# A change to a kernel

A Trainium2 kernel in raw Bass. Each change is traced through the code before it is run; then its result is given, and at the end why.

## The inputs

From the reference program:

~~~python
kernel_name = 'mk_adaln_attn_ffn_d1_seqx_r4_40bc87'
~~~

The reference program's inputs, by name, type and shape:

~~~text
x: float32 [64, 64, 1024]
cond_128: float32 [64, 128]
fside_S_0: float32 [64]
L0_cond_W0: float32 [128, 128]
L0_cond_b0: float32 [128]
L0_cond_W1: float32 [128, 128]
L0_cond_b1: float32 [128]
L0_cond_W2: float32 [128, 8]
L0_cond_b2: float32 [8]
L0_cond_weight: float32 [8, 64, 64, 1]
L0_cond_bias_k: float32 [8, 64]
L0_attn_Wq: float32 [1024, 32, 32]
L0_attn_bq: float32 [32, 32]
L0_attn_Wk: float32 [1024, 32, 1]
L0_attn_bk: float32 [32, 1]
L0_attn_Wv: float32 [1024, 32, 1]
L0_attn_bv: float32 [32, 1]
L0_cond2_weight: float32 [64, 16, 9]
L0_cond2_c_weight: float32 [64, 128]
L0_ffn_packed_weight: uint8 [512, 1024]
L0_ffn_scale: float32 []
L0_ffn_zero_point: float32 []
L0_ffn_bias: float32 [1024]
~~~

## The kernel

This version passes the check below. Parts that the changes do not touch are left out, as marked.

~~~python
import concourse.bass as bass
from concourse import mybir
from contextlib import ExitStack
F32 = mybir.dt.float32
F32R = mybir.dt.float32r
I32 = mybir.dt.int32
U8 = mybir.dt.uint8
ALU = mybir.AluOpType
ACT = mybir.ActivationFunctionType
AX = mybir.AxisListType
P = 128
B, S, D = 64, 64, 1024
DH, NH = 32, 32
KE = 8
R = D // P
G, CG = 4, 16
TAPS, PAD = 9, 4
UB = 4
TU = 2
UT = UB * S
NU = B // UB
NT = NU * TU
SLOTS = 16
W3 = 3 * DH
MW = P + 1
HALF = D // 2
ZLIM = 1000.0
NX = 5
AT = {}
NCOLS = 0
for _name, _n in (("cond", B), ("w0", P), ("w1", P), ("w2", KE), ("b0", 1), ("b1", 1), ("cbias", G), ("part", 1),
                  ("scale", 1), ("zero", 1), ("b2", KE), ("ffnb", R), ("mixb", P), ("brow", W3)):
    AT[_name] = slice(NCOLS, NCOLS + _n)
    NCOLS += _n
def block_program(nc, xt_in, xc_in, cols, mix_w, wq, wvk, conv_w, ctx_w, packed_t, out):
    ctx = ExitStack()
    with ctx:
        def sb(name, shape, dt=F32):
            return ctx.enter_context(nc.sbuf_tensor(name, shape, dt))
        def ps(name):
            return ctx.enter_context(nc.psum_tensor(name, [P, 512], F32))
        def sem(name):
            return ctx.enter_context(nc.semaphore(name))
        xt = sb("xt", [P, NX, R, UT])
        xc = sb("xc", [P, 2, UB, G, MW])
        c_hi = sb("c_hi", [P, UB, G, MW], F32R)
        c_lo = sb("c_lo", [P, UB, G, MW], F32R)
        w3 = sb("w3", [P, R, W3])
        z_sb = sb("z_sb", [P, 2, TU, W3])
        qkv_bias = sb("qkv_bias", [P, TU, W3])
        prob = sb("prob", [P, TU, DH, DH])
        k_sb = sb("k_sb", [P, TU, DH])
# ... lines 53 to 65 left out
        cw = sb("cw", [P, 2, G, P])
        cw_hi = sb("cw_hi", [P, 2, G, P], F32R)
        cw_lo = sb("cw_lo", [P, 2, G, P], F32R)
        mix_t = sb("mix_t", [P, NT, S])
        packed = sb("packed", [P, R, HALF], U8)
        low4 = sb("low4", [P, R, HALF], U8)
        ctx_sb = sb("ctx_sb", [P, G, P])
# ... lines 73 to 75 left out
        ones = sb("ones", [P, P])
        cols_sb = sb("cols_sb", [P, NCOLS])
        cond_sb, w0_sb, w1_sb, w2_sb, b0_sb, b1_sb, cbias_sb, part_sb, sc, zero, b2_all, ffnb, mixb_all, brow_all = (
            cols_sb[:, at] for at in AT.values())
# ... lines 80 to 88 left out
        u_bias = sb("u_bias", [P, G, B])
# ... lines 90 to 93 left out
        wq_home = [xt[:, 1 + c, :, :].rearrange("p r t -> p (r t)") for c in range(4)]
        mixw = prob[:, 0, :, :].rearrange("p d e -> p (d e)")
        mixw_hi = c_hi[:, :, :, :].rearrange("p n g m -> p (n g m)")[:, 0:D]
        mixw_r = c_lo[:, :, :, :].rearrange("p n g m -> p (n g m)")[:, 0:2 * D].rearrange("p (s h i) -> p s h i", h=2, i=S)
        p_f = [ps("p_f0"), ps("p_f1")]
        p_conv = [ps("p_conv0"), ps("p_conv1")]
        p_ut = [ps("p_ut0"), ps("p_ut1")]
        p_sm = [ps("p_sm0"), ps("p_sm1")]
        p_mixed = p_ut + p_f
        def qkv(a):
            return p_sm[a % 2][:, 0:TU * W3].rearrange("p (t w) -> p t w", t=TU)
        def z_ps(a, t):
            return p_sm[a % 2][:, (TU + t) * W3:(TU + t + 1) * W3]
        def top(a):
            return p_sm[a % 2][:, TU * W3:TU * W3 + TU * DH].rearrange("p (t d) -> p t d", t=TU)
        def num(a):
            return p_sm[a % 2][:, TU * W3 + TU * DH:TU * W3 + 2 * TU * DH].rearrange("p (t d) -> p t d", t=TU)
        def col3(a):
            return p_sm[a % 2][:, 4 * W3:5 * W3]
        def o_tr(a):
            return p_sm[a % 2][:, 0:UT]
        o_dram = nc.dram_tensor("o_dram", [NU, UT, DH], F32).ap()
        s_small = sem("s_small")
        s_mw = sem("s_mw")
        s_wq = [sem(f"s_wq{i}") for i in range(4)]
        s_wvk = sem("s_wvk")
        s_cw = sem("s_cw")
        s_ctx = sem("s_ctx")
        s_pk = sem("s_pk")
# ... lines 123 to 132 left out
        s_pe0 = sem("s_pe0")
        s_act0 = sem("s_act0")
        s_mwh = sem("s_mwh")
        s_mwr = sem("s_mwr")
        s_att = sem("s_att")
        s_mixb = sem("s_mixb")
        s_b3 = sem("s_b3")
        s_mixed = sem("s_mixed")
        s_mixt = sem("s_mixt")
        s_w3 = sem("s_w3")
        s_col = sem("s_col")
        s_colc = sem("s_colc")
        s_zp = sem("s_zp")
        s_flag = sem("s_flag")
        s_rest = sem("s_rest")
        s_nib = sem("s_nib")
# ... lines 149 to 151 left out
        s_z = sem("s_z")
        s_zc = sem("s_zc")
        s_mix = sem("s_mix")
# ... lines 155 to 167 left out
        s_otc = sem("s_otc")
        s_x1 = sem("s_x1")
        s_add = sem("s_add")
        s_ch = sem("s_ch")
        s_cl = sem("s_cl")
        s_conv = sem("s_conv")
# ... lines 174 to 180 left out
        def ut_view(t, b, g):
            return t[:, b % 2, :, :].rearrange("p r (n g c) -> p g n r c", n=UB, g=G)[:, g, :, :, :]
        NI = NU + 3
        Z_SLOT = (1, 6)
        CONV_SLOT = (3, 5, 8, 10)
        UT_SLOT = (7, 9, 11, 12)
        MIX_SLOT = 13
        OT_SLOT = 14
        @block.sync
        def _(eng):
            def load_x(u):
                if u >= NX:
                    eng.wait_ge(s_out[u % NX], 32 * (u // NX))
                eng.dma_start(xt[:, u % NX, :, :], xt_in[u]).then_inc(s_x[u % NX], 16)
            def load_c(u):
                if u >= 2:
                    eng.wait_ge(s_cl, G * (u - 1))
                eng.dma_start(xc[:, u % 2, :, :, :], xc_in[u]).then_inc(s_xc[u % 2], 16)
            def store(d, h):
                eng.wait_ge(s_res, 4 * d + 2 * h + 2)
                eng.dma_start(out[d, :, 4 * h:4 * h + 4, :], xt[:, d % NX, 4 * h:4 * h + 4, :]).then_inc(s_out[d % NX], 16)
            def save_o(a, t):
                eng.wait_ge(s_o, TU * a + t + 1)
                eng.dma_start(o_dram[a, t * P:(t + 1) * P, :], o_sb[:, t, :]).then_inc(s_ow, 16)
            def spread_o(a):
                eng.wait_ge(s_ow, 32 * (a + 1))
                if a >= 2:
                    eng.wait_ge(s_add, 3 * G * (a - 1))
                for r in range(R):
                    eng.dma_start(o_c[r * CG:(r + 1) * CG, a % 2, :, :, :].rearrange("c n g d -> c (n g) d"),
                                  o_dram[a].rearrange("(k c) d -> c k d", c=CG)).then_inc(s_oc[a % 2], 16)
            eng.dma_start(cols_sb[:, :], cols).then_inc(s_small, 16)
            eng.dma_start(mixw, mix_w).then_inc(s_mw, 16)
            for c in range(4):
                eng.dma_start(wq_home[c], wq[:, 2 * c:2 * c + 2, :]).then_inc(s_wq[c], 16)
                if c == 1:
                    load_x(0)
            eng.dma_start(packed[:, :, :], packed_t).then_inc(s_pk, 16)
            eng.wait_ge(s_w3, 1)
            load_x(1)
            load_c(0)
            for u in range(2, NX):
                eng.wait_ge(s_w3, u)
                load_x(u)
                if u == 2:
                    load_c(1)
            for i in range(NI):
                a, d = i, i - 2
                if 0 <= d - 1 < NU:
                    store(d - 1, 1)
                if NX <= i + 2 < NU:
                    load_x(i + 2)
                if a < NU:
                    save_o(a, 0)
                if 2 <= i + 1 < NU:
                    load_c(i + 1)
                if a < NU:
                    save_o(a, 1)
                    spread_o(a)
                if 0 <= d < NU:
                    store(d, 0)
            for k in range(NX):
                eng.wait_ge(s_out[k], 32 * len(range(k, NU, NX)))
        @block.gpsimd
        def _(eng):
            eng.memset(att_r[:, :, :].bitcast(F32), 0.0).then_inc(s_zero, 1)
            eng.memset(ident[:, :], 0.0).then_inc(s_ident, 1)
            eng.wait_ge(s_ident, 1)
            eng.affine_select(out=ident[:, :], in_=ident[:, :], compare_op=ALU.not_equal, fill=1.0,
                              base=0, pattern=[[-1, P]], channel_multiplier=1).then_inc(s_ident, 1)
            eng.memset(ones[:, :], 1.0).then_inc(s_ones, 1)
            eng.wait_ge(s_cw, 16)
            eng.wait_ge(s_mixb, 2)
            eng.tensor_copy(cw_hi[:, :, :, :], cw[:, :, :, :]).then_inc(s_cwh, 1)
            eng.wait_ge(s_cwh, 1)
            eng.tensor_tensor(cw_lo[:, :, :, :], cw[:, :, :, :], cw_hi[:, :, :, :].bitcast(F32), ALU.subtract).then_inc(s_cwl, 1)
            def add_o(b, g):
                x4 = xc[:, b % 2, :, g, 1:MW].rearrange("p n (d j) -> p n d j", j=4)
                x0 = xc[:, b % 2, :, g, 0:P].rearrange("p n (d j) -> p n d j", j=4)
                o = o_c[:, b % 2, :, g, :]
                if g == 0:
                    eng.wait_ge(s_xc[b % 2], 16 * (b // 2 + 1))
                    eng.wait_ge(s_oc[b % 2], 16 * R * (b // 2 + 1))
                else:
                    eng.wait_ge(s_add, 3 * (G * b + g))
                eng.tensor_tensor(x4[:, :, :, 0:3], x4[:, :, :, 0:3], o.unsqueeze(3).broadcast_to([P, UB, DH, 3]), ALU.add).then_inc(s_add, 1)
                eng.tensor_tensor(x4[0:64, :, :, 3], x4[0:64, :, :, 3], o[0:64], ALU.add).then_inc(s_add, 1)
                eng.wait_ge(s_add, 3 * (G * b + g) + 1)
                eng.tensor_tensor(x0[64:P, :, :, 0], x0[64:P, :, :, 0], o[64:P], ALU.add).then_inc(s_add, 1)
            def c_low(b, g):
                eng.wait_ge(s_add, 3 * (G * b + min(g + 2, G)))
                eng.wait_ge(s_ch, G * b + g + 1)
                if b:
                    eng.wait_ge(s_conv, G * (b - 1) + g + 1)
                eng.tensor_tensor(c_lo[:, :, g, :], xc[:, b % 2, :, g, :], c_hi[:, :, g, :].bitcast(F32), ALU.subtract).then_inc(s_cl, 1)
            def residual(b, h):
                if h == 0:
                    eng.wait_ge(s_otc, b + 1)
                    eng.wait_ge(s_z, b + 1)
                x4 = xt[:, b % NX, 4 * h:4 * h + 4, :]
                eng.tensor_tensor(x4, x4, o_t[:, :].unsqueeze(1).broadcast_to([P, 4, UT]), ALU.add).then_inc(s_x1, 1)
            for b in range(NU):
                add_o(b, 0)
                add_o(b, 1)
                c_low(b, 0)
                add_o(b, 2)
                c_low(b, 1)
                add_o(b, 3)
                c_low(b, 2)
                c_low(b, 3)
                residual(b, 0)
                residual(b, 1)
        @block.scalar
        def _(eng):
            eng.dma_start(w3[:, :, DH:W3], wvk).then_inc(s_wvk, 16)
            eng.dma_start(cw[:, :, :, :], conv_w).then_inc(s_cw, 16)
            eng.dma_start(ctx_sb[:, :, :], ctx_w).then_inc(s_ctx, 16)
            for n, bias in enumerate((b0_sb, b1_sb)):
                eng.wait_ge(s_pe0, n + 1)
                eng.activation(h_sb[:, n, :], p_sm[0][:, 64 * n:64 * n + 64], ACT.Gelu, bias=bias).then_inc(s_act0, 1)
            eng.wait_ge(s_att, 3)
            eng.activation(att[:, 1, :], att[:, 0, :], ACT.Exp, accum_out=att_s[:, 2:3]).then_inc(s_act0, 1)
            for m in range(8):
                eng.wait_ge(s_mixed, m + 1)
                for h in range(2):
                    rows = slice(h * S, h * S + S)
                    eng.activation(mix_t[rows, :, 8 * m:8 * m + 8].rearrange("p t s -> p s t"),
                                   p_mixed[m % 4][rows, :].rearrange("p (s b) -> p s b", b=B)[:, :, h::2], ACT.Copy).then_inc(s_mixt, 1)
            def convert_weights(half):
                eng.wait_ge(s_nib, half + 1)
                eng.activation(w_ffn[:, :, :, :].rearrange("p r (q e) m -> p (r q) e m", e=2)[:, :, half, :],
                               (low4, packed)[half][:, :, :].rearrange("p r (q m) -> p (r q) m", m=P), ACT.Identity, bias=zp[:, 4:5]).then_inc(s_wf, 1)
            convert_weights(0)
            eng.wait_ge(s_col, 1)
            eng.activation(col3(0), col3(1), ACT.Copy).then_inc(s_colc, 1)
            def z_copy(a):
                eng.wait_ge(s_z, a + 1)
                if a >= 2:
                    eng.wait_ge(s_mix, a - 1)
                if a == 0:
                    for t in range(TU):
                        ins = eng.activation(z_sb[:, 0, t, :], p_conv[t][:, 0:W3], ACT.Copy)
                    ins.then_inc(s_zc, 1)
                else:
                    eng.activation(z_sb[:, a % 2, :, :].rearrange("p t w -> p (t w)"), p_sm[a % 2][:, TU * W3:2 * TU * W3], ACT.Copy).then_inc(s_zc, 1)
            def exp(a, t):
                eng.wait_ge(s_sub, TU * a + t + 1)
                flat = prob[:, t, :, :].rearrange("p d e -> p (d e)")
                eng.activation(flat, flat, ACT.Exp, scale=float(DH) ** -0.5).then_inc(s_exp, 1)
            def c_high(b, g):
                eng.wait_ge(s_add, 3 * (G * b + g + 1))
                if b:
                    eng.wait_ge(s_conv, G * (b - 1) + g + 1)
                eng.activation(c_hi[:, :, g, :], xc[:, b % 2, :, g, :], ACT.Copy).then_inc(s_ch, 1)
            def u_copy(b, g):
                eng.wait_ge(s_conv, G * b + g + 1)
                if G * b + g >= 2:
                    eng.wait_ge(s_ut, G * b + g - 1)
                if b == 0 and g == 0:
                    eng.wait_ge(s_ub, 1)
                for n in range(UB):
                    ins = eng.activation(u_sb[:, g % 2, n * P:(n + 1) * P], p_conv[g % 2][:, n * P:(n + 1) * P], ACT.Identity,
                                         bias=u_bias[:, g, UB * b + n:UB * b + n + 1], scale=sc)
                ins.then_inc(s_u, 1)
            def u_high(b, g):
                eng.wait_ge(s_ut, G * b + g + 1)
                if b >= 2:
                    eng.wait_ge(s_f, 4 * (b - 1))
                eng.activation(ut_view(u_hi, b, g), p_ut[g % 2][:, :].rearrange("p (n r c) -> p n r c", n=UB, r=R), ACT.Copy).then_inc(s_uh, 1)
            def o_repeat(a):
                eng.wait_ge(s_o, TU * (a + 1))
                if a:
                    eng.wait_ge(s_ot, a)
                eng.activation(o_rep[:, :, :, :], o_sb[:, :, :].unsqueeze(3).broadcast_to([P, TU, DH, 4]), ACT.Copy).then_inc(s_orep, 1)
            def ot_copy(a):
                eng.wait_ge(s_ot, a + 1)
                if a:
                    eng.wait_ge(s_x1, 2 * a)
                eng.activation(o_t[:, :], o_tr(a), ACT.Copy).then_inc(s_otc, 1)
            z_copy(0)
            for i in range(NI):
                a, b = i, i - 1
                A, C, Z = a < NU, 0 <= b < NU, a + 1 < NU
                if C:
                    c_high(b, 0)
                    c_high(b, 1)
# ... lines 367 to 375 left out
                    u_copy(b, 1)
                if Z:
                    z_copy(a + 1)
                if i == 0:
                    convert_weights(1)
                if C:
                    u_high(b, 0)
                    u_copy(b, 2)
# ... lines 384 to 393 left out
        def _(eng):
            eng.wait_ge(s_mw, 16)
            eng.tensor_copy(mixw_hi, mixw).then_inc(s_mwh, 1)
            eng.wait_ge(s_small, 16)
            eng.wait_ge(s_mwh, 1)
            for h in range(2):
                eng.scalar_tensor_tensor(out=mixw_r[:, :, h, :], in0=mixw_hi.bitcast(F32).rearrange("p (s i) -> p s i", i=S), scalar=part_sb,
                                         in1=mixw.rearrange("p (s i) -> p s i", i=S), op0=ALU.mult, op1=ALU.add).then_inc(s_mwr, 1)
            eng.wait_ge(s_pe0, 3)
            eng.tensor_tensor(att[:, 0, :], p_sm[0][0:B, 128:128 + KE], b2_sb, ALU.add).then_inc(s_att, 1)
            eng.wait_ge(s_att, 1)
            eng.tensor_reduce(att_s[:, 0:1], att[:, 0, :], AX.X, ALU.max).then_inc(s_att, 1)
            eng.wait_ge(s_att, 2)
            eng.tensor_scalar(att[:, 0, :], att[:, 0, :], att_s[:, 0:1], None, ALU.subtract).then_inc(s_att, 1)
            eng.wait_ge(s_act0, 3)
            eng.reciprocal(att_s[:, 3:4], att_s[:, 2:3]).then_inc(s_att, 1)
            eng.wait_ge(s_att, 4)
            eng.tensor_scalar(att[:, 2, :], att[:, 1, :], att_s[:, 3:4], None, ALU.mult).then_inc(s_att, 1)
            eng.wait_ge(s_att, 5)
            eng.wait_ge(s_zero, 1)
# ... lines 414 to 416 left out
            eng.wait_ge(s_att, 6)
            eng.tensor_tensor(att_r[:, :, KE:2 * KE], att4, att_r[:, :, 0:KE].bitcast(F32), ALU.subtract).then_inc(s_att, 1)
            eng.wait_ge(s_pe0, 4)
            eng.tensor_copy(att_t[:, :], p_sm[0][:, 192:192 + B]).then_inc(s_att, 1)
            eng.wait_ge(s_pe0, 5)
            eng.tensor_copy(bias3[:, :], p_sm[1][:, 0:W3]).then_inc(s_b3, 1)
            eng.wait_ge(s_pe0, 6)
            for h in range(2):
                eng.tensor_copy(mix_bias[h * S:h * S + S, :], p_sm[0][h * S:h * S + S, 256 + h:256 + B:2]).then_inc(s_mixb, 1)
            for c in range(4):
                eng.wait_ge(s_wq[c], 16)
                eng.tensor_reduce(w3[:, 2 * c:2 * c + 2, 0:DH],
                                  wq_home[c].rearrange("p (t d h) -> p t d h", t=2, h=NH), AX.X, ALU.add).then_inc(s_w3, 1)
            eng.tensor_scalar(zp[:, 1:2], zero, ZLIM, -ZLIM, ALU.min, ALU.max).then_inc(s_zp, 1)
            eng.wait_ge(s_zp, 1)
            eng.tensor_copy(zi[:, :], zp[:, 1:2]).then_inc(s_zp, 1)
            eng.wait_ge(s_zp, 2)
            eng.tensor_copy(zp[:, 2:3], zi[:, :]).then_inc(s_zp, 1)
            eng.wait_ge(s_zp, 3)
            eng.tensor_tensor(zp[:, 3:4], zp[:, 2:3], zero, ALU.subtract).then_inc(s_zp, 1)
            eng.tensor_scalar(zp[:, 4:5], zp[:, 2:3], -1.0, None, ALU.mult).then_inc(s_zp, 1)
            eng.wait_ge(s_zp, 4)
            rest = zp[:, 3:4].broadcast_to([P, P])
            eng.tensor_scalar(flag[0:1, 0:1], zp[0:1, 3:4], 0.0, None, ALU.not_equal).then_inc(s_flag, 1)
            eng.tensor_copy(rest_hi[:, :], rest).then_inc(s_rest, 1)
            eng.wait_ge(s_rest, 1)
            eng.tensor_tensor(rest_lo[:, :], rest, rest_hi[:, :].bitcast(F32), ALU.subtract).then_inc(s_rest, 1)
            def unpack():
                eng.wait_ge(s_pk, 16)
                eng.wait_ge(s_zp, 5)
                eng.tensor_scalar(low4[:, :, :], packed[:, :, :], 15, None, ALU.bitwise_and).then_inc(s_nib, 1)
                eng.wait_ge(s_nib, 1)
                eng.tensor_scalar(packed[:, :, :], packed[:, :, :], 4, None, ALU.logical_shift_right).then_inc(s_nib, 1)
            def bias_of_u():
                eng.wait_ge(s_cb, 1)
                for g in range(G):
                    ins = eng.tensor_scalar(u_bias[:, g, :], p_f[0][:, B * g:B * g + B], cbias_sb[:, g:g + 1], sc, ALU.add, ALU.mult)
                ins.then_inc(s_ub, 1)
            def down(v):
                return v.unsqueeze(2).broadcast_to([P, DH, DH])
            def along(v):
                return v.unsqueeze(1).broadcast_to([P, DH, DH])
            def softmax_top(a):
                eng.wait_ge(s_mix, a + 1)
                for t in range(TU):
                    eng.scalar_tensor_tensor(out=qkv_bias[:, t, :], in0=col3(a), scalar=mix_bias[:, TU * a + t:TU * a + t + 1],
                                             in1=bias3[:, :], op0=ALU.mult, op1=ALU.add).then_inc(s_qb, 1)
                eng.wait_ge(s_qb, TU * (a + 1))
                eng.tensor_tensor(k_sb[:, :, :], qkv(a)[:, :, 2 * DH:W3], qkv_bias[:, :, 2 * DH:W3], ALU.add).then_inc(s_qkv, 1)
                eng.tensor_tensor(qkv(a)[:, :, 0:2 * DH], qkv(a)[:, :, 0:2 * DH], qkv_bias[:, :, 0:2 * DH], ALU.add).then_inc(s_qkv, 1)
                q, k = qkv(a)[:, :, 0:DH], k_sb[:, :, :]
                eng.wait_ge(s_qkv, 2 * a + 1)
                for dst, op in ((k_max, ALU.max), (k_min, ALU.min)):
                    eng.tensor_reduce(dst[:, :], k, AX.X, op).then_inc(s_top, 1)
                eng.wait_ge(s_qkv, 2 * a + 2)
                for n, (dst, src) in enumerate(((top(a), k_max), (top2[:, :, :], k_min))):
                    eng.wait_ge(s_top, 5 * a + n + 1)
                    eng.tensor_tensor(dst, q, src[:, :].unsqueeze(2).broadcast_to([P, TU, DH]), ALU.mult).then_inc(s_top, 1)
                eng.wait_ge(s_top, 5 * a + 4)
                eng.tensor_tensor(top(a), top(a), top2[:, :, :], ALU.max).then_inc(s_top, 1)
            def score(a, t):
                eng.tensor_tensor(prob[:, t, :, :], down(qkv(a)[:, t, 0:DH]), along(k_sb[:, t, :]), ALU.mult).then_inc(s_score, 1)
            def subtract(a, t):
                eng.wait_ge(s_score, TU * a + t + 1)
                eng.wait_ge(s_top, 5 * a + 5)
                eng.tensor_tensor(prob[:, t, :, :], prob[:, t, :, :], down(top(a)[:, t, :]), ALU.subtract).then_inc(s_sub, 1)
            def sum_exp(a, t):
                eng.wait_ge(s_exp, TU * a + t + 1)
                eng.tensor_reduce(den[:, t, :], prob[:, t, :, :], AX.X, ALU.add).then_inc(s_den, 1)
            def times_v(a, t):
                eng.wait_ge(s_den, TU * a + t + 1)
                eng.tensor_tensor(prob[:, t, :, :], prob[:, t, :, :], along(qkv(a)[:, t, DH:2 * DH]), ALU.mult).then_inc(s_pv, 1)
            def sum_v(a, t):
                eng.wait_ge(s_pv, TU * a + t + 1)
                eng.tensor_reduce(num(a)[:, t, :], prob[:, t, :, :], AX.X, ALU.add).then_inc(s_num, 1)
            def divide(a, t):
                eng.reciprocal(rden[:, t, :], den[:, t, :]).then_inc(s_rden, 1)
                eng.wait_ge(s_num, TU * a + t + 1)
                eng.wait_ge(s_rden, TU * a + t + 1)
                if a:
                    eng.wait_ge(s_orep, a)
                    eng.wait_ge(s_ow, 32 * a)
                eng.tensor_tensor(o_sb[:, t, :], num(a)[:, t, :], rden[:, t, :], ALU.mult).then_inc(s_o, 1)
            def u_low(b, g):
                eng.wait_ge(s_uh, G * b + g + 1)
                eng.tensor_tensor(ut_view(u_lo, b, g), p_ut[g % 2][:, :].rearrange("p (n r c) -> p n r c", n=UB, r=R),
                                  ut_view(u_hi, b, g).bitcast(F32), ALU.subtract).then_inc(s_ul, 1)
            def finish(d, f):
                eng.wait_ge(s_f, 4 * d + f + 1)
                if f == 0:
                    eng.wait_ge(s_x1, 2 * (d + 1))
                for e in range(2):
                    j = 2 * f + e
                    ins = eng.scalar_tensor_tensor(out=xt[:, d % NX, j, :], in0=p_f[f % 2][:, e * UT:(e + 1) * UT], scalar=ffnb[:, j:j + 1],
                                                   in1=xt[:, d % NX, j, :], op0=ALU.add, op1=ALU.add)
                ins.then_inc(s_res, 1)
            unpack()
            for i in range(NI):
                a, b, d = i, i - 1, i - 2
                A, C, F = a < NU, 0 <= b < NU, 0 <= d < NU
                if 0 <= d - 1 < NU:
                    finish(d - 1, 3)
                if A:
                    softmax_top(a)
                    for t in range(TU):
                        score(a, t)
                        subtract(a, t)
                if F:
                    finish(d, 0)
                for t in range(TU):
                    if A:
                        sum_exp(a, t)
                        times_v(a, t)
                        sum_v(a, t)
                        divide(a, t)
                if i == 0:
                    bias_of_u()
                if F:
                    finish(d, 1)
                if C:
# ... lines 537 to 544 left out
        def _(eng):
            mm = eng.matmul
            def project(a, t):
                if t == 0:
                    eng.wait_ge(s_x[a % NX], 16 * (a // NX + 1))
                    if a >= 2:
                        eng.wait_ge(s_otc, a - 1)
                for r in range(R):
                    last = mm(z_ps(a, t), xt[:, a % NX, r, t * P:(t + 1) * P], w3[:, r, :], start=(r == 0), stop=(r == R - 1))
                if t == TU - 1:
                    last.then_inc(s_z, 1)
            def mix(a):
                eng.wait_ge(s_zc, a + 1)
                for t in range(TU):
                    for h in range(2):
                        rows = slice(h * S, h * S + S)
                        last = mm(qkv(a)[rows, t, :], mix_t[rows, TU * a + t, :], z_sb[rows, a % 2, t, :], start=True, stop=True)
                last.then_inc(s_mix, 1)
            def conv(b, g):
                if b == 0 and g == 0:
                    eng.wait_ge(s_cwl, 1)
                if G * b + g >= 2:
                    eng.wait_ge(s_u, G * b + g - 1)
                eng.wait_ge(s_cl, G * b + g + 1)
                n = 0
                for k in range(2):
                    for w, src in ((cw_hi, c_hi), (cw_hi, c_lo), (cw_lo, c_hi)):
                        last = mm(p_conv[g % 2][:, :], w[:, k, g, :], src[:, :, g, k:k + P], start=(n == 0), stop=(n == 5))
                        n += 1
                last.then_inc(s_conv, 1)
            def transpose_u(b, g):
                eng.wait_ge(s_u, G * b + g + 1)
                if G * b + g >= 2:
                    eng.wait_ge(s_ul, G * b + g - 1)
                for n in range(UB):
                    last = eng.transpose(p_ut[g % 2][:, n * P:(n + 1) * P], u_sb[:, g % 2, n * P:(n + 1) * P], ident[:, :])
                last.then_inc(s_ut, 1)
            def transpose_o(a):
                eng.wait_ge(s_orep, a + 1)
                for t in range(TU):
                    last = eng.transpose(o_tr(a)[:, t * P:(t + 1) * P], o_rep[:, t, :, :].rearrange("p d j -> p (d j)"), ident[:, :])
                last.then_inc(s_ot, 1)
            def linear(d, slot):
                f, e, q = slot // 4, (slot % 4) // 2, slot % 2
# ... lines 589 to 595 left out
                        eng.wait_ge(s_ul, G * (d + 1))
                    if 4 * d + f >= 2:
                        eng.wait_ge(s_res, 4 * d + f - 1)
                if q == 1:
                    with eng.If(inexact != 0):
                        for r in range(R):
                            for u in (u_hi, u_lo):
# ... lines 603 to 607 left out
                if e == 1 and q == 1:
                    last.then_inc(s_f, 1)
            eng.wait_ge(s_small, 16)
            mm(p_sm[0][:, 0:B], w0_sb, cond_sb, start=True, stop=True).then_inc(s_pe0, 1)
            eng.wait_ge(s_act0, 1)
            mm(p_sm[0][:, B:2 * B], w1_sb, h_sb[:, 0, :], start=True, stop=True).then_inc(s_pe0, 1)
            eng.wait_ge(s_act0, 2)
            mm(p_sm[0][0:B, 128:128 + KE], h_sb[:, 1, :], w2_sb, start=True, stop=True).then_inc(s_pe0, 1)
            eng.wait_ge(s_att, 8)
            eng.wait_ge(s_ident, 2)
            eng.transpose(p_sm[0][:, 192:192 + B], att_r[:, :, :].rearrange("b j k -> b (j k)").bitcast(F32), ident[0:B, 0:B]).then_inc(s_pe0, 1)
            eng.wait_ge(s_ones, 1)
            mm(p_sm[1][:, 0:W3], ones[0:NH, :], brow_sb, start=True, stop=True).then_inc(s_pe0, 1)
            eng.wait_ge(s_att, 9)
            mm(p_sm[0][:, 256:256 + B], mixb_sb, att_t[0:2 * KE, :].bitcast(F32), start=True, stop=True).then_inc(s_pe0, 1)
            eng.wait_ge(s_mwr, 2)
            for m in range(8):
                rows = slice(32 * (m // 2), 32 * (m // 2) + 3 * KE)
                if m >= 4:
                    eng.wait_ge(s_mixt, 2 * (m - 3))
                for n in range(8):
                    s = 8 * (m % 2) + n
                    last = mm(p_mixed[m % 4][:, B * n:B * n + B], mixw_r[rows, s, :, :].rearrange("k h i -> k (h i)"),
                              att_t[rows, :], start=True, stop=True)
                last.then_inc(s_mixed, 1)
            eng.wait_ge(s_x[0], 16)
            eng.wait_ge(s_wvk, 16)
            eng.wait_ge(s_b3, 1)
            for r in range(R):
                if r % 2 == 0:
                    eng.wait_ge(s_w3, r // 2 + 1)
                for t in range(TU):
                    last = mm(p_conv[t][:, 0:W3], xt[:, 0, r, t * P:(t + 1) * P], w3[:, r, :], start=(r == 0), stop=(r == R - 1))
                last_col = mm(col3(1), ones[:, :], w3[:, r, :], start=(r == 0), stop=(r == R - 1))
                if r == R - 1:
                    last.then_inc(s_z, 1)
                    last_col.then_inc(s_col, 1)
            eng.wait_ge(s_colc, 1)
            eng.wait_ge(s_mixb, 2)
            eng.wait_ge(s_mixt, 16)
            mix(0)
            eng.wait_ge(s_ctx, 16)
            for g in range(G):
                last = mm(p_f[0][:, B * g:B * g + B], ctx_sb[:, g, :], cond_sb, start=True, stop=True)
            last.then_inc(s_cb, 1)
            eng.wait_ge(s_flag, 1)
            inexact = eng.value_load(flag[0:1, 0:1], min_val=0, max_val=1)
            for i in range(NI):
                a, b, d = i, i - 1, i - 2
                for slot in range(SLOTS):
                    if 0 <= d < NU:
# ... lines 659 to 663 left out
                            conv(b, CONV_SLOT.index(slot))
                    if a < NU and slot == OT_SLOT:
                        transpose_o(a)
                    if a + 1 < NU and slot in Z_SLOT:
                        project(a + 1, Z_SLOT.index(slot))
                    if a + 1 < NU and slot == MIX_SLOT:
                        mix(a + 1)
def kernel(**inputs):
# ... lines 672 to 674 left out
    def arr(name):
        return np.asarray(inputs[name])
# ... lines 677 to 681 left out
    conv_w = np.zeros((R, CG, 2, G, R, CG), np.float32)
# ... lines 683 to 689 left out
    mixb[0:2 * KE] = np.tile(arr("L0_cond_bias_k"), (2, 2))
# ... lines 691 to 698 left out
    def rows(v):
        return np.broadcast_to(v.reshape(1, -1), (P, v.size))
    small = {"cond": arr("cond_128").T, "w0": arr("L0_cond_W0"), "w1": arr("L0_cond_W1"), "w2": arr("L0_cond_W2"),
             "b0": arr("L0_cond_b0").reshape(P, 1), "b1": arr("L0_cond_b1").reshape(P, 1),
             "cbias": np.tile(arr("fside_S_0").reshape(G, CG).T, (R, 1)), "part": part,
             "scale": rows(arr("L0_ffn_scale")), "zero": rows(arr("L0_ffn_zero_point")), "b2": rows(arr("L0_cond_b2")),
             "ffnb": arr("L0_ffn_bias").reshape(P, R), "mixb": mixb, "brow": brow}
    ctx_w = arr("L0_cond2_c_weight").T.reshape(P, G, 1, CG)
# ... lines 707 to 718 left out
    for name, a in arrays.items():
        arrays[name] = a = np.ascontiguousarray(a)
        args[name] = nc.dram_tensor(name + "_in", a.shape, mybir.dt.from_np(a.dtype), kind="ExternalInput").ap()
    args["out"] = nc.dram_tensor("out_0", (NU, P, R, UT), F32, kind="ExternalOutput").ap()
# ... lines 723 to 726 left out
~~~

## The check

Each version is built for the chip and then run in the instruction-level simulator with its race detector on. The run must end, and the outputs must be finite and agree with the reference within bounds. A version can fail by a data race, a semaphore race, a deadlock, NaN or inf, wrong values, a read of memory that it has not written, or a refusal by the build. The simulator fills memory that was never written with NaN and refuses most reads of bytes that still belong to an earlier tile.

## Change 1, to the kernel above

~~~diff
--- before.py
+++ after.py
@@ -5,6 +5,7 @@
 F32R = mybir.dt.float32r
 I32 = mybir.dt.int32
 U8 = mybir.dt.uint8
+U16 = mybir.dt.uint16
 ALU = mybir.AluOpType
 ACT = mybir.ActivationFunctionType
 AX = mybir.AxisListType
@@ -26,6 +27,7 @@
 HALF = D // 2
 ZLIM = 1000.0
 NX = 5
+NZ = 5
 AT = {}
 NCOLS = 0
 for _name, _n in (("cond", B), ("w0", P), ("w1", P), ("w2", KE), ("b0", 1), ("b1", 1), ("cbias", G), ("part", 1),
@@ -46,7 +48,7 @@
         c_hi = sb("c_hi", [P, UB, G, MW], F32R)
         c_lo = sb("c_lo", [P, UB, G, MW], F32R)
         w3 = sb("w3", [P, R, W3])
-        z_sb = sb("z_sb", [P, 2, TU, W3])
+        z_sb = sb("z_sb", [P, NZ, TU, W3])
         qkv_bias = sb("qkv_bias", [P, TU, W3])
         prob = sb("prob", [P, TU, DH, DH])
         k_sb = sb("k_sb", [P, TU, DH])
@@ -102,8 +104,10 @@
         p_mixed = p_ut + p_f
         def qkv(a):
             return p_sm[a % 2][:, 0:TU * W3].rearrange("p (t w) -> p t w", t=TU)
-        def z_ps(a, t):
-            return p_sm[a % 2][:, (TU + t) * W3:(TU + t + 1) * W3]
+        def z_ps(a):
+            if 2 <= a < NZ:
+                return (p_f[0], p_f[1], p_ut[1])[a - 2][:, 0:TU * W3]
+            return p_sm[a % 2][:, TU * W3:2 * TU * W3]
         def top(a):
             return p_sm[a % 2][:, TU * W3:TU * W3 + TU * DH].rearrange("p (t d) -> p t d", t=TU)
         def num(a):
@@ -116,6 +120,7 @@
         s_small = sem("s_small")
         s_mw = sem("s_mw")
         s_wq = [sem(f"s_wq{i}") for i in range(4)]
+        s_half = [sem(f"s_half{c}") for c in (1, 2)]
         s_wvk = sem("s_wvk")
         s_cw = sem("s_cw")
         s_ctx = sem("s_ctx")
@@ -134,12 +139,13 @@
         s_act0 = sem("s_act0")
         s_mwh = sem("s_mwh")
         s_mwr = sem("s_mwr")
+        s_mwd = sem("s_mwd")
         s_att = sem("s_att")
         s_mixb = sem("s_mixb")
         s_b3 = sem("s_b3")
         s_mixed = sem("s_mixed")
         s_mixt = sem("s_mixt")
-        s_w3 = sem("s_w3")
+        s_w3 = [sem(f"s_w3_{c}") for c in range(4)]
         s_col = sem("s_col")
         s_colc = sem("s_colc")
         s_zp = sem("s_zp")
@@ -213,14 +219,14 @@
             eng.dma_start(mixw, mix_w).then_inc(s_mw, 16)
             for c in range(4):
                 eng.dma_start(wq_home[c], wq[:, 2 * c:2 * c + 2, :]).then_inc(s_wq[c], 16)
-                if c == 1:
-                    load_x(0)
+            eng.dma_start(w3[:, :, DH:W3], wvk).then_inc(s_wvk, 16)
+            load_x(0)
             eng.dma_start(packed[:, :, :], packed_t).then_inc(s_pk, 16)
-            eng.wait_ge(s_w3, 1)
-            load_x(1)
+            eng.dma_start(cw[:, :, :, :], conv_w).then_inc(s_cw, 16)
             load_c(0)
-            for u in range(2, NX):
-                eng.wait_ge(s_w3, u)
+            eng.dma_start(ctx_sb[:, :, :], ctx_w).then_inc(s_ctx, 16)
+            for u in range(1, NX):
+                eng.wait_ge(s_w3[u - 1], 1)
                 load_x(u)
                 if u == 2:
                     load_c(1)
@@ -249,8 +255,13 @@
             eng.affine_select(out=ident[:, :], in_=ident[:, :], compare_op=ALU.not_equal, fill=1.0,
                               base=0, pattern=[[-1, P]], channel_multiplier=1).then_inc(s_ident, 1)
             eng.memset(ones[:, :], 1.0).then_inc(s_ones, 1)
+            eng.wait_ge(s_mwr, 1)
+            eng.tensor_copy(mixw_r[:, :, 1, :], mixw_r[:, :, 0, :].bitcast(F32)).then_inc(s_mwd, 1)
+            for c in (1, 2):
+                heads = wq_home[c].rearrange("p (k h) -> p k h", h=NH)
+                eng.wait_ge(s_wq[c], 16)
+                eng.tensor_tensor(heads[:, :, 0:NH // 2], heads[:, :, 0:NH // 2], heads[:, :, NH // 2:NH], ALU.add).then_inc(s_half[c - 1], 1)
             eng.wait_ge(s_cw, 16)
-            eng.wait_ge(s_mixb, 2)
             eng.tensor_copy(cw_hi[:, :, :, :], cw[:, :, :, :]).then_inc(s_cwh, 1)
             eng.wait_ge(s_cwh, 1)
             eng.tensor_tensor(cw_lo[:, :, :, :], cw[:, :, :, :], cw_hi[:, :, :, :].bitcast(F32), ALU.subtract).then_inc(s_cwl, 1)
@@ -270,8 +281,7 @@
             def c_low(b, g):
                 eng.wait_ge(s_add, 3 * (G * b + min(g + 2, G)))
                 eng.wait_ge(s_ch, G * b + g + 1)
-                if b:
-                    eng.wait_ge(s_conv, G * (b - 1) + g + 1)
+                eng.wait_ge(s_conv, G * (b - 1) + g + 1)
                 eng.tensor_tensor(c_lo[:, :, g, :], xc[:, b % 2, :, g, :], c_hi[:, :, g, :].bitcast(F32), ALU.subtract).then_inc(s_cl, 1)
             def residual(b, h):
                 if h == 0:
@@ -282,19 +292,19 @@
             for b in range(NU):
                 add_o(b, 0)
                 add_o(b, 1)
-                c_low(b, 0)
+                if b:
+                    c_low(b, 0)
                 add_o(b, 2)
-                c_low(b, 1)
+                if b:
+                    c_low(b, 1)
                 add_o(b, 3)
-                c_low(b, 2)
-                c_low(b, 3)
+                if b:
+                    c_low(b, 2)
+                    c_low(b, 3)
                 residual(b, 0)
                 residual(b, 1)
         @block.scalar
         def _(eng):
-            eng.dma_start(w3[:, :, DH:W3], wvk).then_inc(s_wvk, 16)
-            eng.dma_start(cw[:, :, :, :], conv_w).then_inc(s_cw, 16)
-            eng.dma_start(ctx_sb[:, :, :], ctx_w).then_inc(s_ctx, 16)
             for n, bias in enumerate((b0_sb, b1_sb)):
                 eng.wait_ge(s_pe0, n + 1)
                 eng.activation(h_sb[:, n, :], p_sm[0][:, 64 * n:64 * n + 64], ACT.Gelu, bias=bias).then_inc(s_act0, 1)
@@ -308,21 +318,21 @@
                                    p_mixed[m % 4][rows, :].rearrange("p (s b) -> p s b", b=B)[:, :, h::2], ACT.Copy).then_inc(s_mixt, 1)
             def convert_weights(half):
                 eng.wait_ge(s_nib, half + 1)
+                eng.wait_ge(s_zp, 5)
                 eng.activation(w_ffn[:, :, :, :].rearrange("p r (q e) m -> p (r q) e m", e=2)[:, :, half, :],
                                (low4, packed)[half][:, :, :].rearrange("p r (q m) -> p (r q) m", m=P), ACT.Identity, bias=zp[:, 4:5]).then_inc(s_wf, 1)
-            convert_weights(0)
             eng.wait_ge(s_col, 1)
             eng.activation(col3(0), col3(1), ACT.Copy).then_inc(s_colc, 1)
             def z_copy(a):
                 eng.wait_ge(s_z, a + 1)
-                if a >= 2:
-                    eng.wait_ge(s_mix, a - 1)
+                if a >= NZ:
+                    eng.wait_ge(s_mix, a - NZ + 1)
                 if a == 0:
                     for t in range(TU):
                         ins = eng.activation(z_sb[:, 0, t, :], p_conv[t][:, 0:W3], ACT.Copy)
                     ins.then_inc(s_zc, 1)
                 else:
-                    eng.activation(z_sb[:, a % 2, :, :].rearrange("p t w -> p (t w)"), p_sm[a % 2][:, TU * W3:2 * TU * W3], ACT.Copy).then_inc(s_zc, 1)
+                    eng.activation(z_sb[:, a % NZ, :, :].rearrange("p t w -> p (t w)"), z_ps(a), ACT.Copy).then_inc(s_zc, 1)
             def exp(a, t):
                 eng.wait_ge(s_sub, TU * a + t + 1)
                 flat = prob[:, t, :, :].rearrange("p d e -> p (d e)")
@@ -358,9 +368,35 @@
                     eng.wait_ge(s_x1, 2 * a)
                 eng.activation(o_t[:, :], o_tr(a), ACT.Copy).then_inc(s_otc, 1)
             z_copy(0)
-            for i in range(NI):
+            z_copy(1)
+            exp(0, 0)
+            exp(0, 1)
+            z_copy(2)
+            convert_weights(0)
+            z_copy(3)
+            o_repeat(0)
+            z_copy(4)
+            ot_copy(0)
+            convert_weights(1)
+            exp(1, 0)
+            c_high(0, 0)
+            exp(1, 1)
+            c_high(0, 1)
+            u_copy(0, 0)
+            c_high(0, 2)
+            u_copy(0, 1)
+            u_high(0, 0)
+            c_high(0, 3)
+            u_copy(0, 2)
+            u_high(0, 1)
+            u_copy(0, 3)
+            u_high(0, 2)
+            u_high(0, 3)
+            o_repeat(1)
+            ot_copy(1)
+            for i in range(2, NI):
                 a, b = i, i - 1
-                A, C, Z = a < NU, 0 <= b < NU, a + 1 < NU
+                A, C, Z = a < NU, 0 <= b < NU, NZ <= a + 1 < NU
                 if C:
                     c_high(b, 0)
                     c_high(b, 1)
@@ -376,8 +412,6 @@
                     u_copy(b, 1)
                 if Z:
                     z_copy(a + 1)
-                if i == 0:
-                    convert_weights(1)
                 if C:
                     u_high(b, 0)
                     u_copy(b, 2)
@@ -396,9 +430,8 @@
             eng.tensor_copy(mixw_hi, mixw).then_inc(s_mwh, 1)
             eng.wait_ge(s_small, 16)
             eng.wait_ge(s_mwh, 1)
-            for h in range(2):
-                eng.scalar_tensor_tensor(out=mixw_r[:, :, h, :], in0=mixw_hi.bitcast(F32).rearrange("p (s i) -> p s i", i=S), scalar=part_sb,
-                                         in1=mixw.rearrange("p (s i) -> p s i", i=S), op0=ALU.mult, op1=ALU.add).then_inc(s_mwr, 1)
+            eng.scalar_tensor_tensor(out=mixw_r[:, :, 0, :], in0=mixw_hi.bitcast(F32).rearrange("p (s i) -> p s i", i=S), scalar=part_sb,
+                                     in1=mixw.rearrange("p (s i) -> p s i", i=S), op0=ALU.mult, op1=ALU.add).then_inc(s_mwr, 1)
             eng.wait_ge(s_pe0, 3)
             eng.tensor_tensor(att[:, 0, :], p_sm[0][0:B, 128:128 + KE], b2_sb, ALU.add).then_inc(s_att, 1)
             eng.wait_ge(s_att, 1)
@@ -418,15 +451,19 @@
             eng.tensor_tensor(att_r[:, :, KE:2 * KE], att4, att_r[:, :, 0:KE].bitcast(F32), ALU.subtract).then_inc(s_att, 1)
             eng.wait_ge(s_pe0, 4)
             eng.tensor_copy(att_t[:, :], p_sm[0][:, 192:192 + B]).then_inc(s_att, 1)
+            for c in range(4):
+                n = NH // 2 if c in (1, 2) else NH
+                if c in (1, 2):
+                    eng.wait_ge(s_half[c - 1], 1)
+                else:
+                    eng.wait_ge(s_wq[c], 16)
+                eng.tensor_reduce(w3[:, 2 * c:2 * c + 2, 0:DH],
+                                  wq_home[c].rearrange("p (t d h) -> p t d h", t=2, h=NH)[:, :, :, 0:n], AX.X, ALU.add).then_inc(s_w3[c], 1)
             eng.wait_ge(s_pe0, 5)
             eng.tensor_copy(bias3[:, :], p_sm[1][:, 0:W3]).then_inc(s_b3, 1)
             eng.wait_ge(s_pe0, 6)
             for h in range(2):
                 eng.tensor_copy(mix_bias[h * S:h * S + S, :], p_sm[0][h * S:h * S + S, 256 + h:256 + B:2]).then_inc(s_mixb, 1)
-            for c in range(4):
-                eng.wait_ge(s_wq[c], 16)
-                eng.tensor_reduce(w3[:, 2 * c:2 * c + 2, 0:DH],
-                                  wq_home[c].rearrange("p (t d h) -> p t d h", t=2, h=NH), AX.X, ALU.add).then_inc(s_w3, 1)
             eng.tensor_scalar(zp[:, 1:2], zero, ZLIM, -ZLIM, ALU.min, ALU.max).then_inc(s_zp, 1)
             eng.wait_ge(s_zp, 1)
             eng.tensor_copy(zi[:, :], zp[:, 1:2]).then_inc(s_zp, 1)
@@ -441,16 +478,15 @@
             eng.tensor_copy(rest_hi[:, :], rest).then_inc(s_rest, 1)
             eng.wait_ge(s_rest, 1)
             eng.tensor_tensor(rest_lo[:, :], rest, rest_hi[:, :].bitcast(F32), ALU.subtract).then_inc(s_rest, 1)
-            def unpack():
-                eng.wait_ge(s_pk, 16)
-                eng.wait_ge(s_zp, 5)
-                eng.tensor_scalar(low4[:, :, :], packed[:, :, :], 15, None, ALU.bitwise_and).then_inc(s_nib, 1)
-                eng.wait_ge(s_nib, 1)
-                eng.tensor_scalar(packed[:, :, :], packed[:, :, :], 4, None, ALU.logical_shift_right).then_inc(s_nib, 1)
+            eng.wait_ge(s_pk, 16)
+            pairs, low = packed[:, :, :].bitcast(U16), low4[:, :, :].bitcast(U16)
+            eng.tensor_scalar(low, pairs, 0x0F0F, None, ALU.bitwise_and).then_inc(s_nib, 1)
+            eng.wait_ge(s_nib, 1)
+            eng.tensor_scalar(pairs, pairs, 4, 0x0F0F, ALU.logical_shift_right, ALU.bitwise_and).then_inc(s_nib, 1)
             def bias_of_u():
                 eng.wait_ge(s_cb, 1)
                 for g in range(G):
-                    ins = eng.tensor_scalar(u_bias[:, g, :], p_f[0][:, B * g:B * g + B], cbias_sb[:, g:g + 1], sc, ALU.add, ALU.mult)
+                    ins = eng.tensor_scalar(u_bias[:, g, :], p_ut[0][:, B * g:B * g + B], cbias_sb[:, g:g + 1], sc, ALU.add, ALU.mult)
                 ins.then_inc(s_ub, 1)
             def down(v):
                 return v.unsqueeze(2).broadcast_to([P, DH, DH])
@@ -510,27 +546,52 @@
                     ins = eng.scalar_tensor_tensor(out=xt[:, d % NX, j, :], in0=p_f[f % 2][:, e * UT:(e + 1) * UT], scalar=ffnb[:, j:j + 1],
                                                    in1=xt[:, d % NX, j, :], op0=ALU.add, op1=ALU.add)
                 ins.then_inc(s_res, 1)
-            unpack()
-            for i in range(NI):
+            def c_low0(g):
+                eng.wait_ge(s_ch, g + 1)
+                eng.tensor_tensor(c_lo[:, :, g, :], xc[:, 0, :, g, :], c_hi[:, :, g, :].bitcast(F32), ALU.subtract).then_inc(s_cl, 1)
+            def attend(a, t):
+                sum_exp(a, t)
+                times_v(a, t)
+                sum_v(a, t)
+                divide(a, t)
+            def scores(a):
+                softmax_top(a)
+                for t in range(TU):
+                    score(a, t)
+                    subtract(a, t)
+            scores(0)
+            attend(0, 0)
+            attend(0, 1)
+            bias_of_u()
+            scores(1)
+            c_low0(0)
+            sum_exp(1, 0)
+            c_low0(1)
+            times_v(1, 0)
+            sum_v(1, 0)
+            c_low0(2)
+            c_low0(3)
+            divide(1, 0)
+            u_low(0, 0)
+            sum_exp(1, 1)
+            u_low(0, 1)
+            times_v(1, 1)
+            u_low(0, 2)
+            u_low(0, 3)
+            sum_v(1, 1)
+            divide(1, 1)
+            for i in range(2, NI):
                 a, b, d = i, i - 1, i - 2
                 A, C, F = a < NU, 0 <= b < NU, 0 <= d < NU
                 if 0 <= d - 1 < NU:
                     finish(d - 1, 3)
                 if A:
-                    softmax_top(a)
-                    for t in range(TU):
-                        score(a, t)
-                        subtract(a, t)
+                    scores(a)
                 if F:
                     finish(d, 0)
-                for t in range(TU):
-                    if A:
-                        sum_exp(a, t)
-                        times_v(a, t)
-                        sum_v(a, t)
-                        divide(a, t)
-                if i == 0:
-                    bias_of_u()
+                if A:
+                    attend(a, 0)
+                    attend(a, 1)
                 if F:
                     finish(d, 1)
                 if C:
@@ -547,18 +608,20 @@
             def project(a, t):
                 if t == 0:
                     eng.wait_ge(s_x[a % NX], 16 * (a // NX + 1))
-                    if a >= 2:
+                    if a >= NZ:
                         eng.wait_ge(s_otc, a - 1)
                 for r in range(R):
-                    last = mm(z_ps(a, t), xt[:, a % NX, r, t * P:(t + 1) * P], w3[:, r, :], start=(r == 0), stop=(r == R - 1))
+                    last = mm(z_ps(a)[:, t * W3:(t + 1) * W3], xt[:, a % NX, r, t * P:(t + 1) * P], w3[:, r, :], start=(r == 0), stop=(r == R - 1))
                 if t == TU - 1:
                     last.then_inc(s_z, 1)
             def mix(a):
                 eng.wait_ge(s_zc, a + 1)
+                if a >= 2:
+                    eng.wait_ge(s_otc, a - 1)
                 for t in range(TU):
                     for h in range(2):
                         rows = slice(h * S, h * S + S)
-                        last = mm(qkv(a)[rows, t, :], mix_t[rows, TU * a + t, :], z_sb[rows, a % 2, t, :], start=True, stop=True)
+                        last = mm(qkv(a)[rows, t, :], mix_t[rows, TU * a + t, :], z_sb[rows, a % NZ, t, :], start=True, stop=True)
                 last.then_inc(s_mix, 1)
             def conv(b, g):
                 if b == 0 and g == 0:
@@ -574,6 +637,8 @@
                 last.then_inc(s_conv, 1)
             def transpose_u(b, g):
                 eng.wait_ge(s_u, G * b + g + 1)
+                if b == 0 and g == 1:
+                    eng.wait_ge(s_zc, 5)
                 if G * b + g >= 2:
                     eng.wait_ge(s_ul, G * b + g - 1)
                 for n in range(UB):
@@ -596,6 +661,8 @@
                         eng.wait_ge(s_ul, G * (d + 1))
                     if 4 * d + f >= 2:
                         eng.wait_ge(s_res, 4 * d + f - 1)
+                    else:
+                        eng.wait_ge(s_zc, 3 + f)
                 if q == 1:
                     with eng.If(inexact != 0):
                         for r in range(R):
@@ -620,7 +687,8 @@
             mm(p_sm[1][:, 0:W3], ones[0:NH, :], brow_sb, start=True, stop=True).then_inc(s_pe0, 1)
             eng.wait_ge(s_att, 9)
             mm(p_sm[0][:, 256:256 + B], mixb_sb, att_t[0:2 * KE, :].bitcast(F32), start=True, stop=True).then_inc(s_pe0, 1)
-            eng.wait_ge(s_mwr, 2)
+            eng.wait_ge(s_mwr, 1)
+            eng.wait_ge(s_mwd, 1)
             for m in range(8):
                 rows = slice(32 * (m // 2), 32 * (m // 2) + 3 * KE)
                 if m >= 4:
@@ -632,27 +700,33 @@
                 last.then_inc(s_mixed, 1)
             eng.wait_ge(s_x[0], 16)
             eng.wait_ge(s_wvk, 16)
+            for r in range(R):
+                if r % 2 == 0:
+                    eng.wait_ge(s_w3[r // 2], 1)
+                for t in range(TU):
+                    last = mm(p_conv[t][:, 0:W3], xt[:, 0, r, t * P:(t + 1) * P], w3[:, r, :], start=(r == 0), stop=(r == R - 1))
+            last.then_inc(s_z, 1)
             eng.wait_ge(s_b3, 1)
             for r in range(R):
-                if r % 2 == 0:
-                    eng.wait_ge(s_w3, r // 2 + 1)
-                for t in range(TU):
-                    last = mm(p_conv[t][:, 0:W3], xt[:, 0, r, t * P:(t + 1) * P], w3[:, r, :], start=(r == 0), stop=(r == R - 1))
-                last_col = mm(col3(1), ones[:, :], w3[:, r, :], start=(r == 0), stop=(r == R - 1))
-                if r == R - 1:
-                    last.then_inc(s_z, 1)
-                    last_col.then_inc(s_col, 1)
+                last = mm(col3(1), ones[:, :], w3[:, r, :], start=(r == 0), stop=(r == R - 1))
+            last.then_inc(s_col, 1)
             eng.wait_ge(s_colc, 1)
             eng.wait_ge(s_mixb, 2)
             eng.wait_ge(s_mixt, 16)
             mix(0)
             eng.wait_ge(s_ctx, 16)
             for g in range(G):
-                last = mm(p_f[0][:, B * g:B * g + B], ctx_sb[:, g, :], cond_sb, start=True, stop=True)
+                last = mm(p_ut[0][:, B * g:B * g + B], ctx_sb[:, g, :], cond_sb, start=True, stop=True)
             last.then_inc(s_cb, 1)
+            for a in range(1, NZ):
+                for t in range(TU):
+                    project(a, t)
+                if a == 2:
+                    mix(1)
+            transpose_o(0)
             eng.wait_ge(s_flag, 1)
             inexact = eng.value_load(flag[0:1, 0:1], min_val=0, max_val=1)
-            for i in range(NI):
+            for i in range(1, NI):
                 a, b, d = i, i - 1, i - 2
                 for slot in range(SLOTS):
                     if 0 <= d < NU:
@@ -664,7 +738,7 @@
                             conv(b, CONV_SLOT.index(slot))
                     if a < NU and slot == OT_SLOT:
                         transpose_o(a)
-                    if a + 1 < NU and slot in Z_SLOT:
+                    if NZ <= a + 1 < NU and slot in Z_SLOT:
                         project(a + 1, Z_SLOT.index(slot))
                     if a + 1 < NU and slot == MIX_SLOT:
                         mix(a + 1)
~~~

### Trace

**1. Diff inventory.**
- Constants: `U16`, `NZ = 5`; `z_sb` goes from 2 to 5 slots.
- `z_ps(a)`: a=2,3,4 go to `p_f[0]`, `p_f[1]`, `p_ut[1]`, others to `p_sm[a%2]`.
- Semaphores: `s_half[2]`, `s_mwd`; `s_w3` becomes four.
- Sync: `wvk`, `cw`, `ctx` loads arrive from ACT; `load_x` waits on `s_w3[u-1]`.
- GpSimd: copies half of `mixw_r`; adds heads in `wq_home[1]`, `wq_home[2]`; loses the `s_mixb` wait; skips `c_low` for b=0.
- ACT: hand-written order for i=0,1; new `z_copy` slots and waits; `s_zp` wait.
- DVE: one `mixw_r` write; `w3` reductions before `bias3` and `mix_bias`; 16-bit unpack; `bias_of_u` from `p_ut[0]`; hand-written order with `c_low0`.
- PE: `z_ps` slicing, `s_otc` in `mix`, `s_zc` waits in `transpose_u` and `linear`, split column sum, ctx product in `p_ut[0]`, four early projections, loop from i=1.

**2. Space and shapes.** `z_sb` grows from 1536 to 3840 bytes per partition, small. `wq_home[c]` has 2048 elements; `(k h)` with h=32 gives k=64. The halves add into heads 0..15, and DVE reduces n=16 of them, so the sum is the same set of terms. All operands are in SBUF, legal on GpSimd.

**3. `wq` homes against `load_x`.** Home c is `xt[1+c]`. Is `load_x(2)` able to overwrite while GpSimd still adds? It waits `s_w3[1]`, incremented by the DVE reduction after `s_half[0]`. Closed. `load_x(1)` waits `s_w3[0]`, and `load_x(4)` waits `s_w3[3]`.

**4. `mixw_r`.** DVE writes h=0 (`s_mwr` 1), GpSimd waits 1 and copies h=1 (`s_mwd`), PE waits for both. Formerly both halves held the same expression. `c_hi` and `c_lo` share the bytes of `mixw_hi` and `mixw_r`: `c_high(0,0)` follows the `s_mixed` 8 wait on ACT, and `c_low0` waits `s_ch`. Ordered.

**5. Unpack.** The u16 view of 512 bytes has 256 elements. `x & 0x0F0F` gives both low nibbles; `(x >> 4) & 0x0F0F` gives both high nibbles with the cross-byte bits masked. The Trainium skill's page on DVE scalar operands states that AND and logical shifts are exact in raw-bit mode and that a uint16 stream is zero-extended and its low 16 bits written back. The in-place op follows `s_nib` 1. ACT reads `zp[:,4:5]` after the added `s_zp` 5.

**6. Early PE.** The `p_conv` products wait `s_x[0]`, `s_wvk` and each `s_w3[r//2]`. The column sum writes `p_sm[1][:,384:480]` after `s_b3`, so the DVE read of `bias3` is over.
Question: ACT then writes `col3(0)` in `p_sm[0]` after `s_col`. DVE reads `p_sm[0][...,256:320]` for `mix_bias`. Before, `s_w3` 4 came after `mix_bias` on DVE and so ordered it. Now DVE runs `w3`, `bias3` (`s_b3`), then `mix_bias`; PE waits only `s_b3` before the column sum. Nothing orders the two DVE reads with the ACT write. The bytes are disjoint (columns 256..319 against 384..479), in one bank. The skill's PSUM page makes same-bank, same-quadrant simultaneous access a collision even at disjoint columns. In time, DVE needs two 32-column copies after `s_b3` (`s_pe0` 6 is long met), while PE runs eight 96-column fp32 products, then ACT starts. Overlap is unlikely; whether the detector demands an order per bank rather than per byte is not settled by the code. This stays open as the main risk.

**7. Early projections.** PE has passed `s_mixt` 16, so `p_f` and `p_ut` are drained of `mix_t` data. `project(1)` writes `p_sm[1]` after `s_colc`. `project(2)`, `(3)`, `(4)` use `p_f[0]`, `p_f[1]`, `p_ut[1]`. Later writers: `linear` f=0 waits `s_zc` 3, f=1 waits 4; `transpose_u(0,1)` waits 5. `p_ut[0]` holds ctx until `bias_of_u`; `u_copy(0,0)` waits `s_ub`, and `transpose_u(0,0)` waits `s_u` 1. Each bank closes.

**8. `mix` and reuse.** `mix(1)` waits `s_zc` 2. `mix(2)` waits `s_zc` 3 and `s_otc` 1, so `o_tr(0)` has left `p_sm[0]`. `project(5)` waits `s_otc` 4, so `ot_copy(3)` is over in `p_sm[1]`. `z_copy(5)` waits `s_mix` 1 before rewriting slot 0; `z_copy(15)` waits 11, which covers `mix(10)`. Correct.

**9. `s_cl` with two incrementers.** DVE makes 1..4, GpSimd the rest. Can `c_low(1,0)` count early? It waits `s_ch` 5; `c_high(1,0)` follows `u_copy(0,3)`, which waits `s_conv` 4, and `conv(0,3)` waits `s_cl` 4. So increment 5 comes after 4. `c_low0` lacks an `s_add` wait, but `c_high(0,g)` waits `s_add` 3(g+1) before its `s_ch`. `load_c(2)` at `s_cl` 4 follows every read of slot 0.

**10. Deadlock walk.**
- ACT: `z_copy(1)` needs `project(1)`; `exp(0,*)` needs `mix(0)`, already issued. `mix(1)` needs only `z_copy(1)`. `z_copy(4)` does not depend on `transpose_o(0)`.
- `c_low0(0)` needs `c_high(0,0)`, after `exp(1,0)`, which needs `s_sub` 3 from `scores(1)`, issued earlier.
- `c_low0(2)` needs `c_high(0,2)`, after `u_copy(0,0)`, hence `conv(0,0)`, which needs `s_cl` 1. Available.
- `c_low0(3)` needs `c_high(0,3)`, after `u_high(0,0)`, hence `transpose_u(0,0)` at slot 7, before `conv(0,2)` at slot 8.
- `transpose_u(0,2)` needs `s_ul` 1; `u_low(0,0)` follows `divide(1,0)`, whose `s_orep` 1 and `s_ow` 32 are from tile 0.
- `transpose_u(0,3)` needs `s_ul` 2, after `sum_exp(1,1)`. Available.
- `ot_copy(1)` needs `s_x1` 2, from `residual(0,*)`, which needs `s_otc` 1. No cycle.
- Sync: `load_c(2)` between `save_o(1,0)` and `save_o(1,1)` needs `s_cl` 4, made before `divide(1,0)`. Fine.

**11. Removed waits.** GpSimd's `s_mixb` wait guarded nothing it touches: `cw`, `cw_hi`, `cw_lo` are their own tensors, and `s_cw` remains. `residual(b,0)` still waits `s_z`, now met earlier. Bodies of `kernel` and `linear` are partly left out and are not guessed.

**12. Weighing.** No byte is shared without order, and no cycle exists. The riskiest new accesses are the projections in `p_f` and `p_ut[1]`, closed by `eng.wait_ge(s_zc, 3 + f)` and `eng.wait_ge(s_zc, 5)`. The remaining exposure is the same-bank pair of step 6, with disjoint bytes and probably separate times. A pass is expected; a bank race is the likeliest failure.

Verdict before the run: it passes the check (chance of passing: 69 in 100).

### Result

The version failed with a data race.

~~~text
PsumBankConflict: PSUM bank conflict (core 0): Activation WRITE(p_sm0) and the earlier DVE READ(p_sm0) both use PSUM bank 6, partitions 0-31, and nothing orders them: the earlier instruction is DVE instruction #17 and engine Activation is only synchronized with DVE instructions through #16.
Prior Instruction I-2106 : DVE TensorCopy wait:S[s_pe0]>=6 out=[dt.float32@mix_bias_set:[[32, 64], [1, 32]]] in=[dt.float32@p_sm0_set+256:[[512, 64], [2, 32]]]  update:S[s_mixb]++1
Current Instruction I-1106 : ACT Activation wait:S[s_col]>=1 out=[dt.float32@p_sm0_set+384:[[512, 128], [1, 96]]] in=[dt.float32@p_sm1_set+384:[[512, 128], [1, 96]], 0, 1, 0] func=ActivationFunctionType.Copy  update:S[s_colc]++1
~~~

## Trying a fix

Step 6 found this pair. I-2106 is its `mix_bias` read on DVE (#17, `s_mixb`), and I-1106 its `col3(0)` write on ACT (`s_col`), meeting in bank 6. The repair must order ACT after both reads; `s_mixb` 2 does so without holding PE's column sum.

~~~diff
--- before.py
+++ after.py
@@ -323,4 +323,5 @@
                                (low4, packed)[half][:, :, :].rearrange("p r (q m) -> p (r q) m", m=P), ACT.Identity, bias=zp[:, 4:5]).then_inc(s_wf, 1)
             eng.wait_ge(s_col, 1)
+            eng.wait_ge(s_mixb, 2)
             eng.activation(col3(0), col3(1), ACT.Copy).then_inc(s_colc, 1)
             def z_copy(a):
~~~

Count 2 covers both `mix_bias` copies, so the ACT write follows every earlier DVE read of `p_sm[0]`. DVE reaches those copies through `s_pe0` 6 and the weight loads, none of which needs `s_colc`, so no cycle arises. `s_mixb` has only these two increments. The remaining risk is a fault this one hid, in the early projections, the hand-written orders, the two incrementers of `s_cl`, or left-out lines; the printed waits appear to close them. Chance of passing: 84 in 100.

The patched version failed with a data race.

~~~text
RaceCondition: Serialization hazard (Pool instruction with Q7 core 0 reading SBUF partitions 64-79 then Pool instruction with Q7 core 4 reading SBUF partitions 64-79): the earlier instruction is Pool instruction #26 and engine Pool is only synchronized with Pool instructions through #24 when the current instruction issues; two Q7 cores both reading, or both writing, the same 16 SBUF partitions at the same time can corrupt data and hang the Pool engine (seen on trn2 hardware). Make the Pool engine wait for the earlier instruction's completion before it issues the current one.
Earlier instruction:
I-453 :  PL TensorTensor wait:S[s_add]>=10 out=[dt.float32@xc_set+264579:[[4128, 64], [516, 4], [4, 32]]] in=[dt.float32@xc_set+264579:[[4128, 64], [516, 4], [4, 32]], dt.float32@o_c_set+65632:[[1024, 64], [128, 4], [1, 32]]] op=AluOpType.add  update:S[s_add]++1
Current instruction:
[cut]
~~~

### A second try, on top of the first

The first fault is gone and another that it hid now shows. I-453 (#26), waiting `s_add` 10, is the `x0[64:P]` add of `add_o(0, 3)`: 3 * 3 + 1 = 10. It starts at partition 64, so core 0 reads 64-79. The next Pool compute instruction is now `residual(0, 0)` over all partitions, where core 4 reads 64-79; it is likely the current one, whose line is cut. Its waits on `s_otc` and `s_z` follow no such add. Formerly `c_low(0, 2)` stood between and waited `s_add` 12; the new `if b:` before the last two `c_low` calls took that wait off Pool. The repair must make Pool wait for 3 * G * (b + 1) adds before `residual`. Within b = 0 `add_o` waits for all earlier adds; later blocks keep `c_low`.

~~~diff
--- before.py
+++ after.py
@@ -286,4 +286,5 @@
             def residual(b, h):
                 if h == 0:
+                    eng.wait_ge(s_add, 3 * G * (b + 1))
                     eng.wait_ge(s_otc, b + 1)
                     eng.wait_ge(s_z, b + 1)
~~~

For b = 0 the wait counts all 12 increments of the four `add_o` calls, so I-453 has completed before `residual` issues. Only Pool increments `s_add`, and all counted adds precede the wait, so neither a deadlock nor a stray count arises; for later blocks the count is already met. What remains is a further hidden fault in the hand-written orders, the 16-bit unpack or the left-out lines. Chance of passing: 85 in 100.

The patched version passed the check.

The pass confirms both waits together; the first run tested `s_mixb` alone, and `s_add` was not tested alone. The patched version was not run on a chip. The patch cures both faults and keeps the change. It gives up overlap of the `col3(0)` copy with the `mix_bias` copies, and of the last adds with `residual(0, 0)`. A wait on `s_mixb` on PE before the column sum would also order the first pair. The first try's list of remaining risks left out the `c_low` calls skipped on Pool, and no printed wait closed the fault there.

## Why change 1 failed

Two rules decide. Accesses by two engines to one PSUM bank and quadrant need an order, disjoint columns included, by the rule that step 6 cited. Before the change, PE's `eng.wait_ge(s_w3, r // 2 + 1)` stood behind the `mix_bias` copies on DVE, and `convert_weights(0)`, ahead of the ACT write, waited for `s_nib`, incremented later still.

The second rule concerns Pool against itself. Q7 cores are counted from the start partition of the operand, as the message shows with core 0 on partitions 64-79. By the Trainium skill's GPSIMD page, consecutive Pool instructions are no barrier between cores. The `c_low` calls of the first block supplied it.

On a chip, simultaneous access to the bank would raise `PSUM_COLLISION` and could corrupt the read. Two short copies against eight matmuls make overlap improbable, but nothing forbids it; not run.

The trace in hindsight. Step 6 found the exact pair and the lost ordering, then left it open: "whether the detector demands an order per bank rather than per byte is not settled by the code". It had itself cited the rule that disjoint columns still collide. Likely timing orders nothing, so the printed waits were enough to call the failure.

Step 12 then weighed shared bytes ("No byte is shared without order") where the bank decides, and ranked the early projections as riskier although step 7 had closed them.

Step 11, "Removed waits", was incomplete. Skipping `c_low` for b=0 also dropped its waits on `s_add`, and `residual` needed one of them: the first try's message cuts the current instruction, but the order of the Pool code leads to `residual(0, 0)`, and the pass with the wait placed there bears it out. On `s_add`, step 9 checked only that `c_high` still waits for it, which holds ACT back and not Pool. The patched version restores the wait in `residual`.

To carry over. When instructions are reordered, moved or skipped, list what each lost wait used to cover beyond its own producer, including order between instructions of one engine. For PSUM accesses by two engines, compare banks and quadrants rather than columns; for Pool, compare start partitions wherever the partitions of two instructions overlap. Do not let expected timing stand in for an order.
